# A change to a kernel

A Trainium2 kernel in raw Bass. Each change is traced through the code before it is run; then its result is given, and at the end why.

## The inputs

The reference program's inputs, by name, type and shape:

~~~text
L0_attn_x: float32 [8, 512, 256]
L0_attn_Wq: float32 [256, 256]
L0_attn_Wk: float32 [256, 256]
L0_attn_Wv: float32 [256, 256]
L0_attn_Wo: float32 [256, 256]
L0_ffn_wq_gate: int32 [704, 256]
L0_ffn_s_gate: float32 [704]
L0_ffn_wq_up: int32 [704, 256]
L0_ffn_s_up: float32 [704]
L0_ffn_wq_down: int32 [256, 704]
L0_ffn_s_down: float32 [256]
L1_attn_ln_w: float32 [256]
L1_attn_ln_b: float32 [256]
L1_attn_W_in: float32 [256, 1288]
L1_attn_dt_bias: float32 [8]
L1_attn_A_log: float32 [8]
L1_attn_D: float32 [8]
L1_attn_norm_w: float32 [512]
L1_attn_W_out: float32 [512, 256]
L1_attn_fc1_w: float32 [256, 1024]
L1_attn_fc1_b: float32 [1024]
L1_attn_fc2_w: float32 [1024, 256]
L1_attn_fc2_b: float32 [256]
L1_ffn_gate_w: float32 [704, 256]
L1_ffn_up_w: float32 [704, 256]
L1_ffn_down_w: float32 [256, 704]
L1_ffn_gate_s: float32 [704]
L1_ffn_up_s: float32 [704]
L1_ffn_down_s: float32 [256]
~~~

## The kernel

This version passes the check below. Parts that the changes do not touch are left out, as marked.

~~~python
from contextlib import ExitStack
import numpy as np
import concourse.bass as bass
from concourse import mybir
ALU = mybir.AluOpType
ACT = mybir.ActivationFunctionType
F32 = mybir.dt.float32
F16 = mybir.dt.float16
I32 = mybir.dt.int32
P = 128
NB, S, D = 8, 512, 256
KD = D // P
NT = S // P
HID = 704
NPAIR = HID // P
NMIX = NPAIR
NUP = 2 * NPAIR + 1
HALF = P // 2
DI, DXB, NH, HD = 512, 128, 8, 64
NG = 2
GH = NH // NG
INTER = 1024
KI = DI // P
KF = INTER // P
CZ, CX, CDT, CC = 0, DI, DI + 2 * DXB, DI + 2 * DXB + NH
NSMALL = 2 * DXB + NH
WIN = CC + DI
EPS = 1e-5
WS = 64.0
ZERO_POINT = 128.0
DECAY_FLOOR = -110.0
MASKED = -30000.0
SSM_DENOM = float(D) ** 0.5 / S
def at(b, per, k):
    return b * per + k
def plan(names, first):
    count, uses = [0] * 4, {}
    for i, name in enumerate(names):
        uses[name] = (first + i % 4, count[i % 4])
        count[i % 4] += 1
    return uses, {first + j: count[j] for j in range(4)}
QKV_USES = [f"{w}{m}" for m in range(KD) for w in "kvq"]
X_USES = ([f"o{i}" for i in range(NT // 2)] + [f"tr{m}" for m in range(KD)] + [f"up{t}" for t in range(NUP)]
          + [f"dn{i}" for i in range(NT // 2)] + QKV_USES + [f"hs{m}" for m in range(KD)])
SCHED = [("Z", "down"), ("Y", "gate"), ("Y", "proj"), ("X", "out"), ("Y", "decays"), ("Y", "seg", 0), ("Y", "seg", 1),
         ("X", "res"), ("Y", "seg", 2), ("Y", "seg", 3), ("Y", "fc1"), ("X", "tr"), ("Y", "fc2"), ("Y", "pairs", 0), ("Y", "pairs", 1),
         ("X", "up", 0, 3), ("Y", "chunk", 0), ("X", "up", 3, 4), ("Y", "pairs", 2), ("X", "up", 4, 5),
         ("Y", "turned", 0), ("Y", "chunk", 1), ("X", "up", 5, 6), ("Y", "pairs", 3), ("X", "up", 6, 8),
         ("Y", "turned", 1), ("Y", "chunk", 2), ("X", "up", 8, 11), ("Y", "turned", 2), ("Y", "chunk", 3),
         ("X", "down"), ("W", "split"), ("X", "sum", 0), ("X", "sum", 1), ("Y", "turned", 3), ("Y", "out"),
         ("W", "qkv", 0), ("W", "vh", 0), ("Y", "norm"), ("X", "hat"), ("W", "qkv", 1), ("Y", "tr"), ("X", "tr2"),
         ("W", "vh", 1), ("Y", "up", 0, 11),
         ("X", "hs"), ("X", "x2")]
EXACT = ("up0", "dn0", "up1", "dn1")
EXACT_TURN = {("X", "up", 0, 3): "up0", ("X", "up", 5, 6): "dn0", ("X", "down"): "up1", ("X", "sum", 1): "dn1",
              ("X", "tr2"): None}
HIGH_TURN = {("Y", "proj"): "dn0", ("X", "out"): "win", ("X", "res"): "fc1", ("X", "up", 3, 4): "wout",
             ("X", "up", 4, 5): "up1", ("X", "up", 6, 8): "fc2", ("X", "up", 8, 11): "dn1"}
LOW_TURN = {("Y", "proj"): "dn0", ("X", "res"): "win", ("X", "up", 0, 3): "fc1", ("X", "up", 4, 5): "wout",
            ("X", "up", 5, 6): "up1", ("X", "up", 8, 11): "fc2", ("X", "down"): "dn1"}
LAST_X = SCHED[:SCHED.index(("X", "up", 8, 11))] + [
    ("X", "up", 8, 9), ("Y", "turned", 2), ("Y", "chunk", 3), ("X", "up", 9, 11), ("Y", "turned", 3), ("Y", "out"),
    ("X", "down"), ("Y", "norm"), ("Y", "tr"), ("X", "sum", 0), ("Y", "up", 0, 2), ("X", "sum", 1), ("Y", "up", 2, 6),
    ("X", "hat"), ("Y", "up", 6, 11), ("X", "tr2"), ("X", "hs"), ("X", "x2")]
Y_PARTS = {"down": lambda: [f"dn{i}" for i in range(NT // 2)],
           "proj": lambda: [f"sm{i}" for i in range(NT)] + ["bt"] + [f"ct{j}" for j in range(GH)],
           "gate": lambda: [f"z{i}" for i in range(NT)], "decays": lambda: ["cum"],
           "seg": lambda c: [f"seg{c}_{g}" for g in range(NG)], "pairs": lambda c: [f"g{c}_{g}" for g in range(NG)],
           "chunk": lambda c: [f"yi{c}"] + ([f"yx{c}"] if c else []) + ([f"ds{c}"] if c < NT - 1 else []),
           "turned": lambda c: [f"ty{c}"], "fc1": lambda: [f"f{t}" for t in range(KF)],
           "fc2": lambda: [f"m{i}" for i in range(NT // 2)], "out": lambda: [f"o{i}" for i in range(NT // 2)],
           "norm": lambda: [],
           "tr": lambda: [f"tq{m}" for m in range(KD)], "up": lambda a, e: [f"up{t}" for t in range(a, e)]}
Y_USES = []
for ch, kind, *arg in [s for s in SCHED if s[0] == "Y"] + [s for s in SCHED if s[0] == "Z"]:
    Y_USES += Y_PARTS[kind](*arg)
XU, XN = plan(X_USES, 0)
QKV_COUNT = {k: sum(XU[u][0] == k for u in QKV_USES) for k in range(4)}
YU, YN = plan(Y_USES, 4)
USES = {"X": (XU, XN), "Y": (YU, YN)}
WEIGHTS = [
    ("wqkv", KD, 3 * D, False, WS), ("wo", KD, D, False, WS), ("up0", KD, NUP * P, True, 1.0),
    ("dn0", NPAIR + 1, D, True, 1.0), ("win", KD, WIN, False, WS), ("fc1", KD, INTER, False, WS),
    ("wout", KI, D, False, WS), ("up1", KD, NUP * P, False, 1.0), ("fc2", KF, D, False, WS),
    ("dn1", NPAIR + 1, D, False, 1.0)]
WIDX = {w[0]: i for i, w in enumerate(WEIGHTS)}
WIDE = ("up0", "win", "up1")
STAGE = max(k * c for n, k, c, _, _ in WEIGHTS if n in WIDE)
def same_stage_before(i):
    users = [j for j in range(i) if (WEIGHTS[j][0] in WIDE) == (WEIGHTS[i][0] in WIDE)]
    return users[-1] + 1 if users else 0
COLS = {"lnw": KD, "lnb": KD, "fc1b": KF, "normw": KI, "sup0": NUP, "sup1": NUP}
ROWS = {"dtb": NH, "alog": NH, "dskip": NH, "sdn0": D, "sdn1": D, "fc2b": D}
def starts(sizes):
    ends = np.cumsum([0] + list(sizes.values())).tolist()
    return dict(zip(sizes, ends))
def build(nc, ins, out):
    with ExitStack() as ctx:
        def sb(name, shape, dt=F32):
            return ctx.enter_context(nc.sbuf_tensor(name, shape, dt))
        def sem(name):
            return ctx.enter_context(nc.semaphore(name))
        bank = [ctx.enter_context(nc.psum_tensor(f"bank{i}", [P, 512], F32)) for i in range(8)]
        full = [sem(f"full{i}") for i in range(8)]
        hi = {n: sb(f"{n}_hi", [P, k, c], F16) for n, k, c, _, _ in WEIGHTS}
        lo = {n: sb(f"{n}_lo", [P, k, c], F16) for n, k, c, _, _ in WEIGHTS}
        decay = sb("decay", [P, (NT + 1) * NH * P])
        def stage(n, k, c):
            return decay[:, 0:k * c] if n in WIDE else decay[:, STAGE:STAGE + k * c]
        cols, rows = sb("cols", [P, sum(COLS.values())]), sb("rows", [P, sum(ROWS.values())])
        col = {n: cols[:, c:c + COLS[n]] for n, c in starts(COLS).items()}
        row = {n: rows[:, c:c + ROWS[n]] for n, c in starts(ROWS).items()}
        ident = sb("ident", [P, P])
        allone = sb("allone", [P, P])
        upto = sb("upto", [P, P])
        after = sb("after", [P, P])
        upto16, after16 = sb("upto16", [P, P], F16), sb("after16", [P, P], F16)
        negid = sb("negid", [P, P], F16)
        past = sb("past", [P, GH, P], F16)
        spare = sb("spare", [P, 1])
        rest = sb("rest", [P, len(EXACT)])
        all_exact = sb("all_exact", [1, 1], I32)
        half = sb("half", [P, NT])
        eps, ws2_di, ws2_eps = sb("eps", [P, NT]), sb("ws2_di", [P, NT]), sb("ws2_eps", [P, NT])
        zero_point = sb("zero_point", [P, 1])
        normws = sb("normws", [P, KI])
        aneg = sb("aneg", [P, NH])
        xt = sb("xt", [P, KD, S])
        xn = sb("xn", [P, NT, D])
        xh, xl = sb("xh", [P, KD, S], F16), sb("xl", [P, KD, S], F16)
        ksb = sb("ksb", [P, KD, S])
        kv = sb("kv", [P, S])
        vh32 = ksb
# ... lines 134 to 136 left out
        bT = sb("bT", [P, S])
        cT = sb("cT", [P, GH, S])
        hs32 = cT[:, 0:KD, :]
        xbn = sb("xbn", [P, NT, 2 * DXB])
        zs = sb("zs", [P, NT, DI])
# ... lines 142 to 146 left out
        E = decay[:, 0:NT * NH * P].rearrange("p (c h t) -> p c h t", c=NT, h=NH)
        Rh, Rl = ([decay[:, (2 * k + i) * NH * P // 2:(2 * k + i + 1) * NH * P // 2].bitcast(F16).rearrange(
            "p (h t) -> p h t", h=NH) for k in (NT - 1, NT)] for i in range(2))
        ah, al = sb("ah", [P, NT, NH], F16), sb("al", [P, NT, NH], F16)
        xdt = sb("xdt", [P, 2, NH, HD])
        xw = sb("xw", [P, NH, HD])
        st = sb("st", [P, NG, GH, HD])
        yy = sb("yy", [P, 2, DI])
        sq = sb("sq", [P, DI], F16)
        ss = sb("ss", [P, NT])
        rmsv, rms = sb("rmsv", [P, NT]), sb("rms", [P, NT])
        ygh, ygl = sb("ygh", [P, KI, S], F16), sb("ygl", [P, KI, S], F16)
        wide_h, wide_l = sb("wide_h", [P, KF, S], F16), sb("wide_l", [P, KF, S], F16)
        glh, gll = wide_h, wide_l
        F = {}
        for ch in "XY":
            F[ch] = dict(
                r=sb(f"r{ch}", [P, NT, D]), xa=sb(f"xa{ch}", [P, NT, D]),
                stats=sb(f"stats{ch}", [P, NT, 6]), mv=sb(f"mv{ch}", [P, NT, 2]),
                ve=sb(f"ve{ch}", [P, NT]), rs=sb(f"rs{ch}", [P, NT]),
                th=xh if ch == "X" else hsh, tl=xl if ch == "X" else hsl,
                sg=sb(f"sg{ch}", [P, S]), h32=sb(f"h32{ch}", [P, 2, S]), hh=wide_h, hl=wide_l)
        gl32 = F["Y"]["h32"]
        vx, rx2, vy, hsc, twice = (sb(n, [P, NT]) for n in ("vx", "rx2", "vy", "hsc", "twice"))
        hat = F["X"]["xa"]
        yout = sb("yout", [P, NT, D])
        w_in = [sem("w_in_wide"), sem("w_in_narrow")]
        rows_in = sem("rows_in")
        w_hi, w_lo = sem("w_hi"), sem("w_lo")
        consts, masks, aneg_done, normws_done, zp_done = (
            sem(n) for n in ("consts", "masks", "aneg_done", "normws_done", "zp_done"))
        rest_done, exact_summed, exact_done = sem("rest_done"), sem("exact_summed"), sem("exact_done")
        xt_in, xn_in, stored = sem("xt_in"), sem("xn_in"), sem("stored")
        xh_done, xl_done, k_done, kv_done, cum_done, vh_done, vhh_done, vhl_done = (
            sem(n) for n in ("xh_done", "xl_done", "k_done", "kv_done", "cum_done", "vh_done", "vhh_done", "vhl_done"))
        C = {ch: {n: sem(f"{n}_{ch}") for n in (
            "part", "r", "stats", "mv", "ve", "rs", "xa", "th", "tl", "sg", "h", "hh", "hl")} for ch in "XY"}
        (rx2_done, vx_done, vxe_done, vy_done, hsc_done, twice_done, hat_done, x2_done, x2b_done, hs_done, hsh_done,
         hsl_done, bT_done, cT_done, xbn_done, dtz_done, z_done, absz_done, e_done, u_done, l_done, dt_step, dt_done,
         dta_done, a_done, ah_done, al_done, decs_done, Rh_done, Rl_done, E_done, W_done, xdt_done, xw_done, st_step, st_done, dx_done, yi_done,
         yb_done, y_done, yg_done, ss_done, rms_step, rms_done, ygh_done, ygl_done, gl_done, glh_done, gll_done,
         m_done, yhalf_done, yout_done) = (sem(n) for n in (
             "rx2_done vx_done vxe_done vy_done hsc_done twice_done hat_done x2_done x2b_done hs_done hsh_done "
             "hsl_done bT_done cT_done xbn_done dtz_done z_done absz_done e_done u_done l_done dt_step dt_done "
             "dta_done a_done ah_done al_done decs_done Rh_done Rl_done E_done W_done xdt_done xw_done st_step st_done dx_done yi_done "
             "yb_done y_done yg_done ss_done rms_step rms_done ygh_done ygl_done gl_done glh_done gll_done "
             "m_done yhalf_done yout_done").split())
        RN = {"X": NT, "Y": NT}
        release = {"X": {}, "Y": {}}
        for m in range(KD):
            release["X"].update({f"k{m}": (k_done, KD, m + 1), f"v{m}": (kv_done, KD, m + 1),
                                 f"q{m}": (vh_done, KD, m + 1), f"tr{m}": (C["X"]["tl"], KD, m + 1),
                                 f"hs{m}": (hs_done, KD, m + 1)})
            release["Y"][f"tq{m}"] = (C["Y"]["tl"], KD, m + 1)
        for ch in "XY":
            for t in range(2 * NPAIR):
                release[ch][f"up{t}"] = (C[ch]["h" if t % 2 else "sg"], NPAIR + 1, t // 2 + 1)
            release[ch][f"up{2 * NPAIR}"] = (C[ch]["h"], NPAIR + 1, NPAIR + 1)
            for i in range(NT // 2):
# ... lines 206 to 221 left out
        def wait_before(eng, signal, b, per, k):
            if not isinstance(b, int) or b:
                eng.wait_ge(signal, at(b, per, k - per))
        def filled(eng, ch, name, b):
            k, n = USES[ch][0][name]
            value = at(b, USES[ch][1][k], n + 1)
            if name in QKV_USES:
                value = at(b, XN[k], n + 1 - XN[k])
                if isinstance(b, int) and b == 0:
                    value = 1 + [u for u in QKV_USES if XU[u][0] == k].index(name)
            if ch == "X" and not (name in QKV_USES and isinstance(b, int) and b == 0):
                value = value + QKV_COUNT[k]
                if isinstance(b, int) and b == NB - 1 and name.startswith("hs"):
                    value -= QKV_COUNT[k]
            eng.wait_ge(full[k], value)
            return bank[k]
        def use(ch, name):
            return USES[ch][0][name][0]
        def per_engine(eng, phases):
            def turn(bw, bx, by, bz, sched=SCHED):
                for step in sched:
                    ch, kind, *arg = step
                    b = {"W": bw, "X": bx, "Y": by, "Z": bz}[ch]
                    if b is not None and (ch, kind) in phases:
                        phases[ch, kind](b, *arg)
                    if isinstance(bx, int) and bx == 0:
                        if "weight" in phases and step in phases["weights at"]:
                            phases["weight"](phases["weights at"][step])
                        if "rest" in phases and step in EXACT_TURN:
                            phases["rest"](EXACT_TURN[step])
            def turns():
                turn(2, 1, 0, None)
                with eng.Fori(2, NB - 1) as i:
                    turn(i + 1, i, i - 1, i - 2)
                turn(None, NB - 1, NB - 2, NB - 3, LAST_X)
                turn(None, None, NB - 1, NB - 2)
                turn(None, None, None, NB - 1)
            for step in SCHED:
                if step[0] == "W" and step[:2] in phases:
                    phases[step[:2]](0, *step[2:])
                if step == ("W", "qkv", 0) and "weight" in phases:
                    phases["weight"]("up0")
            turn(1, 0, None, None)
            if "both ways" in phases:
                phases["both ways"](turns)
            else:
                turns()
        block = ctx.enter_context(nc.Block())
        @block.sync
        def _(sp):
            def load_xt(b):
                wait_before(sp, xl_done, b, 1, 1)
                sp.dma_start(xt[:], ins["xt"][bass.ds(b, 1)].rearrange("o (k p) s -> (o p) k s", p=P)).then_inc(xt_in, 16)
            def load_xn(b):
                wait_before(sp, C["X"]["r"], b, RN["X"], NT // 2)
                sp.dma_start(xn[:], ins["x"][bass.ds(b, 1)].rearrange("o (i p) d -> (o p) i d", p=P)).then_inc(xn_in, 16)
            def load_x(b):
                load_xt(b)
                load_xn(b)
            def store(b):
                sp.wait_ge(yout_done, b + 1)
                sp.dma_start(out[bass.ds(b, 1)].rearrange("o (i p) d -> (o p) i d", p=P), yout[:]).then_inc(stored, 16)
            for i, (n, k, c, integer, _) in enumerate(WEIGHTS):
                if same_stage_before(i):
                    sp.wait_ge(w_lo, same_stage_before(i))
                dst = stage(n, k, c)
                sp.dma_start(dst.bitcast(I32) if integer else dst, ins[n]).then_inc(w_in[n not in WIDE], 16)
                if n == "wqkv":
                    load_xt(0)
                if n == "wo":
                    load_xn(0)
                if n == "up0":
                    sp.dma_start(cols[:], ins["cols"]).then_inc(rows_in, 16)
                    sp.dma_start(rows[:], ins["rows"].partition_broadcast(P)).then_inc(rows_in, 16)
                if n == "win":
                    load_x(1)
            load_x(2)
            with sp.Fori(3, NB) as b:
                load_x(b)
                store(b - 3)
            for b in range(NB - 3, NB):
                store(b)
            sp.wait_ge(stored, 16 * NB + 1)
        @block.tensor
        def _(pe):
            def fill(ch, name, b):
                k, n = USES[ch][0][name]
                names = [u for u, (bank_, _) in USES[ch][0].items() if bank_ == k]
                ahead = lambda u: int(ch == "X" and u in QKV_USES)
                for back in range(1, len(names) + 1):
                    before = names[(n - back) % len(names)]
                    batch = b - ahead(name) + ahead(before) - (back > n)
                    turn_ = b - ahead(name) - (back > n)
                    if not isinstance(b, int) or (0 <= batch < NB and (turn_ >= 0 or turn_ == -1 and ahead(before))):
                        signal, per, which = release[ch][before]
                        pe.wait_ge(signal, at(batch, per, which))
                        break
                return bank[k]
            skipped = set()
            def three(dst, lh, ll, rh, rl, first=True, last=True, shared=False):
                passes = [(lh, rh)] + ([(lh, rl)] if rl is not None else []) + ([(ll, rh)] if ll is not None else [])
                for n, (a, c) in enumerate(passes):
                    end = nc.tensor.matmul(dst, a, c, start=first and n == 0, stop=last and n == len(passes) - 1,
                                           skip_group_check=shared)
                return end
            def low_part(w, *where):
                return None if w in skipped else lo[w][where]
            def product(dst, lh, ll, rh, rl, tiles, ready=None):
                for n, k in enumerate(tiles):
                    if ready:
                        ready(k)
                    last = three(dst, lh(k), ll(k), rh(k), rl(k), n == 0, n == len(tiles) - 1)
                return last
            def chan_tile(dst, w, c0, act_h, act_l, m=P, ready=None):
                return product(dst, lambda k: hi[w][:, k, c0:c0 + m], lambda k: low_part(w, slice(0, P), k, slice(c0, c0 + m)),
                               lambda k: act_h[:, k, :], lambda k: act_l[:, k, :], range(KD), ready)
            def tok_tile(dst, i, act_h, act_l, w, c0, n, tiles):
                return product(dst, lambda k: act_h[:, k, i * P:(i + 1) * P], lambda k: act_l[:, k, i * P:(i + 1) * P],
                               lambda k: hi[w][:, k, c0:c0 + n], lambda k: low_part(w, slice(0, P), k, slice(c0, c0 + n)),
                               tiles)
            def transposes(ch, b, names, src):
                for m in range(KD):
                    dst = fill(ch, names[m], b)
                    for i in range(NT):
                        last = nc.tensor.transpose(dst[:, i * P:(i + 1) * P], src[:, i, m * P:(m + 1) * P], ident[:])
                    last.then_inc(full[use(ch, names[m])], 1)
            def qkv(b, m):
                pe.wait_ge(xl_done, at(b, 1, 1))
                for w, c0 in (("k", D), ("v", 2 * D), ("q", 0)):
                    dst = fill("X", f"{w}{m}", b)
                    chan_tile(dst[:], "wqkv", c0 + m * P, xh, xl).then_inc(full[use("X", f"{w}{m}")], 1)
            def two_rows(dst, pair, a_h, a_l, w, k, end):
                for j in range(2):
# ... lines 355 to 367 left out
            def rows_of_two(dst, pair, a_h, a_l, w, tiles, ready):
                for k in range(tiles):
                    ready(k)
                    last = two_rows(dst, pair, a_h, a_l, w, k, k == tiles - 1)
                return last
            def attn_out(b):
                if isinstance(b, int) and b == 0:
                    pe.wait_ge(w_lo, WIDX["wo"] + 1)
                for i in range(NT // 2):
                    dst = fill("X", f"o{i}", b)
                    rows_of_two(dst, i, vhh, vhl, "wo", KD, lambda k: pe.wait_ge(vhl_done, at(b, KD, k + 1))
                                ).then_inc(full[use("X", f"o{i}")], 1)
            def x_tr(b):
                pe.wait_ge(C["X"]["xa"], at(b, 1, 1))
                transposes("X", b, ["tr0", "tr1"], F["X"]["xa"])
            def up(ch, w):
                def go(b, a, e):
                    if isinstance(b, int) and b == 0:
                        pe.wait_ge(w_lo, WIDX[w] + 1)
                    for t in range(a, e):
                        dst = fill(ch, f"up{t}", b)
                        chan_tile(dst[:], w, t * P, F[ch]["th"], F[ch]["tl"],
                                  ready=(lambda k: pe.wait_ge(C[ch]["tl"], at(b, KD, k + 1))) if t == 0 else None
                                  ).then_inc(full[use(ch, f"up{t}")], 1)
                return go
            def down(ch, w, b, i):
                if isinstance(b, int) and b == 0:
                    pe.wait_ge(w_lo, WIDX[w] + 1)
                dst = fill(ch, f"dn{i}", b)
                rows_of_two(dst, i, F[ch]["hh"], F[ch]["hl"], w, NPAIR + 1,
                            lambda k: pe.wait_ge(C[ch]["hl"], at(b, NPAIR + 1, k + 1))).then_inc(
                    full[use(ch, f"dn{i}")], 1)
            def x_down(b):
                for i in range(NT // 2):
                    down("X", "dn0", b, i)
            def z_down(b):
                if isinstance(b, int) and b == 0:
                    pe.wait_ge(w_lo, WIDX["dn1"] + 1)
                f = F["Y"]
                dst = [fill("Y", f"dn{i}", b) for i in range(NT // 2)]
# ... lines 408 to 413 left out
            def x_tr2(b):
                pe.wait_ge(hat_done, at(b, 1, 1))
                transposes("X", b, ["hs0", "hs1"], hat)
            def proj(b):
                for i in range(NT):
                    dst = fill("Y", f"sm{i}", b)
                    tok_tile(dst[:, 0:NSMALL], i, hsh, hsl, "win", CX, NSMALL, range(KD)).then_inc(
                        full[use("Y", f"sm{i}")], 1)
                dst = fill("Y", "bt", b)
                chan_tile(dst[:], "win", CX + DXB, hsh, hsl).then_inc(full[use("Y", "bt")], 1)
                for j in range(GH):
                    dst = fill("Y", f"ct{j}", b)
                    chan_tile(dst[:], "win", CC + j * P, hsh, hsl).then_inc(full[use("Y", f"ct{j}")], 1)
            def decays(b):
                dst = fill("Y", "cum", b)
                pe.wait_ge(a_done, at(b, 1, 1))
                av = aexp[:].rearrange("p c h -> p (c h)")
                nc.tensor.matmul(dst[:, 0:NT * NH], upto[:], av, start=True, stop=True)
                nc.tensor.matmul(dst[:, NT * NH:2 * NT * NH], allone[:], av, start=True, stop=True)
                nc.tensor.matmul(dst[:, 2 * NT * NH:3 * NT * NH], after[:], av, start=True, stop=True).then_inc(
                    full[use("Y", "cum")], 1)
            def gate(b):
                if isinstance(b, int) and b == 0:
                    pe.wait_ge(w_lo, len(WEIGHTS))
                pe.wait_ge(hsl_done, at(b, KD, KD))
                for i in range(NT):
                    dst = fill("Y", f"z{i}", b)
                    tok_tile(dst[:], i, hsh, hsl, "win", CZ, DI, range(KD)).then_inc(full[use("Y", f"z{i}")], 1)
            def seg(b, c):
                for g in range(NG):
# ... lines 444 to 448 left out
                    nc.tensor.matmul(dst[:], after16[:], Rl[c % 2][:, group, :], start=False, stop=False)
                    nc.tensor.matmul(dst[:], negid[:], past[:], start=False, stop=True).then_inc(
                        full[use("Y", f"seg{c}_{g}")], 1)
            def pairs(b, c):
                tok_part = slice(c * P, (c + 1) * P)
                for g in range(NG):
# ... lines 455 to 458 left out
                    part = slice(g * HD, (g + 1) * HD)
                    nc.tensor.matmul(dst[:], bT[part, tok_part], cT[part, :, tok_part], start=True, stop=True).then_inc(
                        full[use("Y", f"g{c}_{g}")], 1)
            def chunk(b, c):
# ... lines 463 to 484 left out
            def turned(b, c):
                dst = fill("Y", f"ty{c}", b)
                pe.wait_ge(yg_done, at(b, NT, c + 1))
                for k in range(KI):
                    last = nc.tensor.transpose(dst[:, k * P:(k + 1) * P], yy[:, c % 2, k * P:(k + 1) * P], ident[:])
                last.then_inc(full[use("Y", f"ty{c}")], 1)
            def fc1(b):
                for t in range(KF):
                    dst = fill("Y", f"f{t}", b)
                    chan_tile(dst[:], "fc1", t * P, hsh, hsl).then_inc(full[use("Y", f"f{t}")], 1)
            def fc2(b):
                for i in range(NT // 2):
                    dst = fill("Y", f"m{i}", b)
                    rows_of_two(dst, i, glh, gll, "fc2", KF, lambda k: pe.wait_ge(gll_done, at(b, KF, k + 1))
                                ).then_inc(full[use("Y", f"m{i}")], 1)
            def y_out(b):
                for i in range(NT):
                    dst = fill("Y", f"o{i // 2}", b) if i % 2 == 0 else dst
                    pe.wait_ge(ygl_done, at(b, NT, i + 1))
                    last = tok_tile(dst[:, i % 2 * D:(i % 2 + 1) * D], i, ygh, ygl, "wout", 0, D, range(KI))
                    if i % 2:
                        last.then_inc(full[use("Y", f"o{i // 2}")], 1)
            def y_tr(b):
                pe.wait_ge(C["Y"]["xa"], at(b, 1, 1))
                transposes("Y", b, ["tq0", "tq1"], F["Y"]["xa"])
            def rest_sum(name):
                if name is not None:
                    return
                pe.wait_ge(rest_done, len(EXACT))
                for n in range(len(EXACT)):
                    last = nc.tensor.matmul(bank[4][:, 0:1], allone[:], rest[:, n:n + 1], start=n == 0,
                                            stop=n == len(EXACT) - 1)
                last.then_inc(exact_summed, 1)
            def both_ways(turns):
                pe.wait_ge(exact_done, 1)
                yes = pe.value_load(all_exact[:], min_val=0, max_val=1)
                with pe.If(yes):
                    skipped.update(EXACT)
                    turns()
                    skipped.clear()
                with pe.Else():
                    turns()
            pe.wait_ge(masks, 7)
            pe.wait_ge(w_lo, WIDX["wqkv"] + 1)
            per_engine(pe, {
                "rest": rest_sum, "both ways": both_ways,
                ("W", "qkv"): qkv, ("X", "out"): attn_out, ("X", "tr"): x_tr, ("X", "up"): up("X", "up0"),
                ("X", "down"): x_down, ("X", "tr2"): x_tr2, ("Y", "proj"): proj, ("Y", "gate"): gate,
                ("Y", "decays"): decays, ("Y", "seg"): seg, ("Y", "pairs"): pairs, ("Y", "chunk"): chunk,
                ("Y", "turned"): turned, ("Y", "fc1"): fc1, ("Y", "fc2"): fc2, ("Y", "out"): y_out,
                ("Y", "tr"): y_tr, ("Y", "up"): up("Y", "up1"), ("Z", "down"): z_down})
        @block.scalar
        def _(act):
            def weight(name):
                i = WIDX[name]
                n, k, c, integer, scale = WEIGHTS[i]
                act.wait_ge(w_in[n not in WIDE], 16 * sum((w[0] in WIDE) == (n in WIDE) for w in WEIGHTS[:i + 1]))
                src, dst = stage(n, k, c), hi[n][:].rearrange("p k c -> p (k c)")
                if n == "wout":
                    act.wait_ge(normws_done, 1)
                    for kk in range(KI):
                        last = nc.scalar.activation(hi[n][:, kk, :], src[:, kk * c:(kk + 1) * c], ACT.Copy,
                                                    scale=normws[:, kk:kk + 1])
                elif integer:
                    act.wait_ge(zp_done, 1)
                    last = nc.scalar.activation(dst, src.bitcast(I32), ACT.Identity, bias=zero_point[:], scale=scale)
                else:
                    last = nc.scalar.activation(dst, src, ACT.Copy, scale=scale)
                last.then_inc(w_hi, 1)
            def rest_of(name):
                if name is None:
                    return
                n = EXACT.index(name)
                act.wait_ge(w_lo, WIDX[name] + 1)
                if n:
                    act.wait_ge(rest_done, n)
                flat = lo[name][:].rearrange("p k c -> p (k c)")
                scratch = zs[:].rearrange("p c d -> p (c d)").bitcast(F16)[:, 0:flat.shape[-1]]
                nc.scalar.activation(scratch, flat, ACT.Square, accum_out=rest[:, n:n + 1]).then_inc(rest_done, 1)
            def split(b):
                act.wait_ge(xt_in, at(b, 16, 16))
                nc.scalar.copy(xh[:], xt[:]).then_inc(xh_done, 1)
            def qkv(b, m):
                src = filled(act, "X", f"k{m}", b)
                nc.scalar.activation(ksb[:, m, :], src[:], ACT.Copy, scale=WS ** -2).then_inc(k_done, 1)
            def vh(b, m):
                act.wait_ge(vh_done, at(b, KD, m + 1))
                nc.scalar.copy(vhh[:, m, :], vh32[:, m, :]).then_inc(vhh_done, 1)
            def split_tr(ch, names):
                def go(b):
                    for m in range(KD):
                        src = filled(act, ch, names[m], b)
                        nc.scalar.copy(F[ch]["th"][:, m, :], src[:]).then_inc(C[ch]["th"], 1)
                return go
            def up(ch, scales):
                def go(b, a, e):
                    f = F[ch]
                    for t in range(a, e):
                        p0, p1 = (0, P) if t < 2 * NPAIR else (HALF, P)
                        pair = t // 2 if t < 2 * NPAIR else NPAIR
                        if t % 2 == 0:
                            src = filled(act, ch, f"up{t}", b)
                            if pair:
                                act.wait_ge(C[ch]["h"], at(b, NPAIR + 1, pair))
                            if t < 2 * NPAIR:
                                nc.scalar.activation(f["sg"][:], src[:], ACT.Silu,
                                                     scale=col[scales][:, t:t + 1]).then_inc(C[ch]["sg"], 1)
                            else:
                                nc.scalar.activation(f["sg"][HALF:P, :], src[0:HALF, :], ACT.Silu,
                                                     scale=col[scales][0:HALF, t:t + 1]).then_inc(C[ch]["sg"], 1)
                        if t % 2 or t == 2 * NPAIR:
                            act.wait_ge(C[ch]["h"], at(b, NPAIR + 1, pair + 1))
                            nc.scalar.copy(f["hh"][p0:P, pair, :], f["h32"][p0:P, pair % 2, :]).then_inc(C[ch]["hh"], 1)
                return go
            def x_tr2(b):
                for m in range(KD):
                    src = filled(act, "X", f"hs{m}", b)
                    nc.scalar.activation(hs32[:, m, :], src[:], ACT.Identity, bias=col["lnb"][:, m:m + 1],
                                         scale=col["lnw"][:, m:m + 1]).then_inc(hs_done, 1)
            def proj(b):
                for i in range(NT):
                    src = filled(act, "Y", f"sm{i}", b)
                    nc.scalar.activation(xbn[:, i, :], src[:, 0:2 * DXB], ACT.Copy, scale=1 / WS).then_inc(xbn_done, 1)
                act.preload_act_table_set("natural_log_exp_and_others")
                src = filled(act, "Y", "bt", b)
                nc.scalar.activation(bT[:], src[:], ACT.Copy, scale=1 / WS).then_inc(bT_done, 1)
                for j in range(GH):
                    if j == 0:
                        act.wait_ge(absz_done, at(b, 1, 1))
                        nc.scalar.activation(dte[:], dta[:], ACT.Exp, scale=-1.0).then_inc(e_done, 1)
                    if j == 1:
                        act.wait_ge(u_done, at(b, 1, 1))
                        nc.scalar.activation(dtl[:], dtu[:], ACT.Ln).then_inc(l_done, 1)
                    src = filled(act, "Y", f"ct{j}", b)
                    nc.scalar.activation(cT[:, j, :], src[:], ACT.Copy, scale=1 / WS).then_inc(cT_done, 1)
            def decays(b):
                src = filled(act, "Y", "cum", b)
                nc.scalar.activation(decs[:].rearrange("p w c h -> p (w c h)"), src[:, 0:3 * NT * NH], ACT.Exp).then_inc(
                    decs_done, 1)
            def gate(b):
                for i in range(NT):
                    src = filled(act, "Y", f"z{i}", b)
                    nc.scalar.activation(zs[:, i, :], src[:], ACT.Silu, scale=1 / WS).then_inc(z_done, 1)
            def seg(b, c):
                for g in range(NG):
                    src = filled(act, "Y", f"seg{c}_{g}", b)
                    nc.scalar.activation(E[:, c, g * GH:(g + 1) * GH, :].rearrange("p h t -> p (h t)"), src[:],
                                         ACT.Exp).then_inc(E_done, 1)
            def turned(b, c):
                act.wait_ge(yg_done, at(b, NT, c + 1))
                if c:
                    act.wait_ge(ss_done, at(b, NT, c))
                nc.scalar.activation(sq[:], yy[:, c % 2, :], ACT.Square, accum_out=ss[:, c:c + 1]).then_inc(ss_done, 1)
                src = filled(act, "Y", f"ty{c}", b)
                nc.scalar.copy(ygh[:, :, c * P:(c + 1) * P], src[:].rearrange("p (k t) -> p k t", k=KI)).then_inc(
                    ygh_done, 1)
            def fc1(b):
                for t in range(KF):
                    src = filled(act, "Y", f"f{t}", b)
                    if t >= 2:
                        act.wait_ge(gll_done, at(b, KF, t - 1))
                    nc.scalar.activation(gl32[:, t % 2, :], src[:], ACT.Gelu_apprx_tanh, bias=col["fc1b"][:, t:t + 1],
                                         scale=1 / WS).then_inc(gl_done, 1)
            weight("wqkv")
            split(0)
            weight("wo")
            act.wait_ge(rows_in, 16 * 2)
            nc.scalar.activation(aneg[:], row["alog"][:], ACT.Exp).then_inc(aneg_done, 1)
            per_engine(act, {
# ... lines 654 to 659 left out
        def _(dve):
# ... lines 661 to 665 left out
            for tile, value in ((half, -0.5), (eps, EPS), (ws2_di, WS ** 2 / DI), (ws2_eps, WS ** 2 * EPS)):
                v.memset(tile[:], value).then_inc(consts, 1)
            def weight(name):
                i = WIDX[name]
                n, k, c, integer, scale = WEIGHTS[i]
                src, high, low_ = stage(n, k, c), hi[n], lo[n]
                dve.wait_ge(w_hi, i + 1)
                if n == "wout":
                    for kk in range(KI):
                        last = v.scalar_tensor_tensor(out=low_[:, kk, :], in0=src[:, kk * c:(kk + 1) * c],
                                                      scalar=normws[:, kk:kk + 1], in1=high[:, kk, :],
                                                      op0=ALU.mult, op1=ALU.subtract)
                else:
                    last = v.scalar_tensor_tensor(out=low_[:].rearrange("p k c -> p (k c)"),
                                                  in0=src.bitcast(I32) if integer else src,
                                                  scalar=-ZERO_POINT if integer else scale,
                                                  in1=high[:].rearrange("p k c -> p (k c)"),
                                                  op0=ALU.add if integer else ALU.mult, op1=ALU.subtract)
                last.then_inc(w_lo, 1)
            def low(out, src, high):
                return v.tensor_tensor(out, src, high, ALU.subtract)
# ... lines 687 to 696 left out
            def normed(ch, out, scale, done):
                f = F[ch]
                for i in range(NT):
                    last = v.tensor_scalar(out[:, i, :], f["r"][:, i, :], f["mv"][:, i, 0:1], scale[:, i:i + 1],
                                           ALU.subtract, ALU.mult)
                last.then_inc(done, 1)
            def split(b):
                dve.wait_ge(xh_done, at(b, 1, 1))
                low(xl[:], xt[:], xh[:]).then_inc(xl_done, 1)
# ... lines 706 to 730 left out
            def split_tr(ch, names):
                def go(b):
                    for m in range(KD):
                        dve.wait_ge(C[ch]["th"], at(b, KD, m + 1))
                        low(F[ch]["tl"][:, m, :], bank[use(ch, names[m])][:], F[ch]["th"][:, m, :]).then_inc(
                            C[ch]["tl"], 1)
                return go
            def up(ch, scales):
# ... lines 739 to 752 left out
                return go
            def down(ch, scale_row, b, i):
                f = F[ch]
                src = filled(dve, ch, f"dn{i}", b)
# ... lines 757 to 762 left out
            def z_down(b):
                for i in range(NT // 2):
                    down("Y", "sdn1", b, i)
                norm_stats("Y", b, 1)
                dve.wait_ge(C["Y"]["rs"], at(b, 2, 2))
                dve.wait_ge(stored, at(b, 16, 1))
                normed("Y", yout, F["Y"]["rs"], yout_done)
            def x_sum(b, i):
                down("X", "sdn0", b, i)
                if i:
                    norm_stats("X", b, 1)
            def x_hat(b):
                dve.wait_ge(hsc_done, at(b, 1, 1))
                normed("X", hat, hsc, hat_done)
            def x_x2(b):
                dve.wait_ge(twice_done, at(b, 1, 1))
                normed("X", x2, twice, x2_done)
            def x_hs(b):
                for m in range(KD):
                    dve.wait_ge(hs_done, at(b, KD, m + 1))
                    v.tensor_copy(hsh[:, m, :], hs32[:, m, :]).then_inc(hsh_done, 1)
                    dve.wait_ge(hsh_done, at(b, KD, m + 1))
                    low(hsl[:, m, :], hs32[:, m, :], hsh[:, m, :]).then_inc(hsl_done, 1)
            def proj(b):
                for i in range(NT):
                    src = filled(dve, "Y", f"sm{i}", b)
# ... lines 789 to 792 left out
                v.scalar_tensor_tensor(out=dta[:], in0=dtz[:], scalar=-1.0, in1=dtz[:], op0=ALU.mult,
                                       op1=ALU.max).then_inc(absz_done, 1)
                dve.wait_ge(e_done, at(b, 1, 1))
                v.tensor_scalar(dtu[:], dte[:], 1.0, None, ALU.add).then_inc(u_done, 1)
# ... lines 797 to 803 left out
                dve.wait_ge(l_done, at(b, 1, 1))
                v.tensor_tensor(dtq[:], dtq[:], dtl[:], ALU.max).then_inc(dt_step, 1)
                dve.wait_ge(dt_step, at(b, 9, 4))
                v.tensor_tensor(dtq[:], dtq[:], dtd[:], ALU.min).then_inc(dt_step, 1)
# ... lines 808 to 817 left out
                v.scalar_tensor_tensor(out=dt[:].rearrange("p c h -> p (c h)"), in0=dtz[:], scalar=0.0, in1=dtq[:],
                                       op0=ALU.max, op1=ALU.add).then_inc(dt_done, 1)
                dve.wait_ge(dt_done, at(b, 1, 1))
                v.tensor_tensor(dta[:].rearrange("p (c h) -> p c h", c=NT), dt[:],
                                aneg[:].unsqueeze(1).to_broadcast([P, NT, NH]), ALU.mult).then_inc(dta_done, 1)
                dve.wait_ge(dta_done, at(b, 1, 1))
                v.tensor_scalar(aexp[:].rearrange("p c h -> p (c h)"), dta[:], DECAY_FLOOR, None, ALU.max).then_inc(
                    a_done, 1)
                dve.wait_ge(a_done, at(b, 1, 1))
# ... lines 827 to 831 left out
            def seg(b, c):
                if c < NT - 2:
                    exponents(b, c + 2)
            def exponents(b, c):
                for n in range(NG):
                    group = slice(n * GH, (n + 1) * GH)
                    if c >= 2:
                        filled(dve, "Y", f"seg{c - 2}_{n}", b)
                    dve.wait_ge(al_done, at(b, 1, 1))
                    v.tensor_tensor(Rl[c % 2][:, group, :], al[:, c, group].unsqueeze(2).to_broadcast([P, GH, P]),
                                    upto16[:].unsqueeze(1).to_broadcast([P, GH, P]), ALU.mult).then_inc(Rl_done, 1)
            def pairs(b, c):
                for g in range(NG):
                    src = filled(dve, "Y", f"g{c}_{g}", b)
                    dve.wait_ge(E_done, at(b, NT * NG, c * NG + g + 1))
                    w = E[:, c, g * GH:(g + 1) * GH, :].rearrange("p h t -> p (h t)")
                    v.tensor_tensor(w, src[:], w, ALU.mult).then_inc(W_done, 1)
# ... lines 849 to 878 left out
            def turned(b, c):
                dve.wait_ge(ygh_done, at(b, NT, c + 1))
                tok_part = slice(c * P, (c + 1) * P)
                low(ygl[:, :, tok_part], bank[use("Y", f"ty{c}")][:].rearrange("p (k t) -> p k t", k=KI),
                    ygh[:, :, tok_part]).then_inc(ygl_done, 1)
            def fc1(b):
                for t in range(KF):
                    dve.wait_ge(gl_done, at(b, KF, t + 1))
                    v.tensor_copy(glh[:, t, :], gl32[:, t % 2, :]).then_inc(glh_done, 1)
            def fc2(b):
                dve.wait_ge(x2b_done, at(b, 1, 1))
                for i in range(NT // 2):
                    src = filled(dve, "Y", f"m{i}", b)
                    x2p = x2[:, 2 * i:2 * i + 2, :].rearrange("p i d -> p (i d)")
                    v.scalar_tensor_tensor(out=x2p, in0=src[:], scalar=1 / WS, in1=x2p, op0=ALU.mult,
                                           op1=ALU.add).then_inc(m_done, 1)
# ... lines 895 to 905 left out
            def y_norm(b):
                f = F["Y"]
                dve.wait_ge(C["Y"]["rs"], at(b, 2, 1))
                normed("Y", f["xa"], f["rs"], C["Y"]["xa"])
            def exact(name):
                if name is None:
                    dve.wait_ge(exact_summed, 1)
                    v.tensor_scalar(all_exact[:], bank[4][0:1, 0:1], 0.0, None, ALU.is_equal).then_inc(exact_done, 1)
# ... lines 914 to 917 left out
            dve.wait_ge(rows_in, 16 * 2)
            v.tensor_scalar(normws[:], col["normw"][:], WS, None, ALU.mult).then_inc(normws_done, 1)
            dve.wait_ge(aneg_done, 1)
            v.tensor_scalar(aneg[:], aneg[:], -1.0, None, ALU.mult).then_inc(aneg_done, 1)
# ... lines 922 to 930 left out
        def _(pool):
            g = nc.gpsimd
            for tile, value in ((ident, 0.0), (upto, 1.0), (after, 1.0), (upto16, 1.0), (after16, 1.0), (negid, 0.0),
                                (past, 1.0)):
                g.memset(tile[:], value).then_inc(consts, 1)
            pool.wait_ge(consts, 13)
            g.affine_select(out=ident[:], in_=ident[:], pattern=[[-1, P]], compare_op=ALU.not_equal, fill=1.0, base=0,
# ... lines 938 to 950 left out
            def inv_root(ch, b, turn):
                f, c = F[ch], C[ch]
                pool.wait_ge(c["mv"], at(b, 2, turn + 1))
                g.tensor_tensor(f["ve"][:], f["mv"][:, :, 1], eps[:], ALU.add).then_inc(c["ve"], 1)
                pool.wait_ge(c["ve"], at(b, 2, turn + 1))
                g.tensor_tensor(f["rs"][:], f["ve"][:], half[:], ALU.pow).then_inc(c["rs"], 1)
            def vh(b, m):
                pool.wait_ge(vhh_done, at(b, KD, m + 1))
                g.tensor_tensor(vhl[:, m, :], vh32[:, m, :], vhh[:, m, :], ALU.subtract).then_inc(vhl_done, 1)
# ... lines 960 to 992 left out
            def x_x2(b):
                pool.wait_ge(x2_done, at(b, 1, 1))
                g.tensor_tensor(x2[:], x2[:], row["fc2b"][:].unsqueeze(1).to_broadcast([P, NT, D]), ALU.add).then_inc(
                    x2b_done, 1)
            def proj(b):
                for c in range(2):
                    exponents(b, c)
            def seg(b, c):
                if c < NT - 2:
                    exponents(b, c + 2)
            def exponents(b, c):
                for n in range(NG):
                    group = slice(n * GH, (n + 1) * GH)
                    if c >= 2:
                        filled(pool, "Y", f"seg{c - 2}_{n}", b)
                    pool.wait_ge(ah_done, at(b, 1, 1))
                    g.tensor_tensor(Rh[c % 2][:, group, :], ah[:, c, group].unsqueeze(2).to_broadcast([P, GH, P]),
                                    upto16[:].unsqueeze(1).to_broadcast([P, GH, P]), ALU.mult).then_inc(Rh_done, 1)
# ... lines 1011 to 1034 left out
            def chunk(b, c):
                pool.wait_ge(z_done, at(b, NT, c + 1))
                if c:
                    pool.wait_ge(y_done, at(b, NT - 1, c))
                else:
                    pool.wait_ge(yi_done, at(b, NT, 1))
                g.tensor_tensor(yy[:, c % 2, :], yy[:, c % 2, :], zs[:, c, :], ALU.mult).then_inc(yg_done, 1)
            def turned(b, c):
# ... lines 1043 to 1049 left out
                g.tensor_tensor(rms[:], rms[:], half[:], ALU.pow).then_inc(rms_done, 1)
            def fc1(b):
                for t in range(KF):
                    pool.wait_ge(glh_done, at(b, KF, t + 1))
                    g.tensor_tensor(gll[:, t, :], gl32[:, t % 2, :], glh[:, t, :], ALU.subtract).then_inc(gll_done, 1)
            per_engine(pool, {
# ... lines 1056 to 1059 left out
def ktiles(w):
    k, c = w.shape
    if k % P:
        w = np.concatenate([w, w[k // P * P:]])
    return np.ascontiguousarray(w.reshape(-1, P, c).transpose(1, 0, 2)).reshape(P, -1)
def up_order(gate, up):
    parts = []
    for t in range(NPAIR):
        parts += [gate[t * P:(t + 1) * P], up[t * P:(t + 1) * P]]
    return np.concatenate(parts + [gate[NPAIR * P:], up[NPAIR * P:]])
def columns(v):
    return np.ascontiguousarray(v.reshape(-1, P).T)
def kernel(**inputs):
# ... lines 1073 to 1075 left out
    win = a["L1_attn_W_in"]
# ... lines 1077 to 1080 left out
        "wqkv": ktiles(np.concatenate([a["L0_attn_Wq"].T, a["L0_attn_Wk"].T, a["L0_attn_Wv"].T], axis=1)),
        "wo": ktiles(a["L0_attn_Wo"].T),
        "up0": ktiles(up_order(a["L0_ffn_wq_gate"], a["L0_ffn_wq_up"]).T), "dn0": ktiles(a["L0_ffn_wq_down"].T),
        "win": ktiles(np.concatenate([z, x, bp, dt_, cp], axis=1)), "fc1": ktiles(a["L1_attn_fc1_w"]),
        "wout": ktiles(a["L1_attn_W_out"]), "fc2": ktiles(a["L1_attn_fc2_w"]),
        "up1": ktiles(up_order(a["L1_ffn_gate_w"], a["L1_ffn_up_w"]).T), "dn1": ktiles(a["L1_ffn_down_w"].T),
# ... lines 1087 to 1092 left out
    ins = {n: nc.dram_tensor(f"in_{n}", v.shape, mybir.dt.from_np(v.dtype), kind="ExternalInput").ap()
           for n, v in arrays.items()}
    out = nc.dram_tensor("out", (NB, S, D), F32, kind="ExternalOutput").ap()
# ... lines 1096 to 1099 left out
~~~

## The check

Each version is built for the chip and then run in the instruction-level simulator with its race detector on. The run must end, and the outputs must be finite and agree with the reference within bounds. A version can fail by a data race, a semaphore race, a deadlock, NaN or inf, wrong values, a read of memory that it has not written, or a refusal by the build. The simulator fills memory that was never written with NaN and refuses most reads of bytes that still belong to an earlier tile.

## Change 1, to the kernel above

~~~diff
--- before.py
+++ after.py
@@ -52,12 +52,12 @@
          ("W", "vh", 1), ("Y", "up", 0, 11),
          ("X", "hs"), ("X", "x2")]
 EXACT = ("up0", "dn0", "up1", "dn1")
-EXACT_TURN = {("X", "up", 0, 3): "up0", ("X", "up", 5, 6): "dn0", ("X", "down"): "up1", ("X", "sum", 1): "dn1",
+EXACT_TURN = {("X", "up", 4, 5): "up0", ("X", "up", 6, 8): "dn0", ("X", "up", 8, 11): "dn1", ("X", "down"): "up1",
               ("X", "tr2"): None}
-HIGH_TURN = {("Y", "proj"): "dn0", ("X", "out"): "win", ("X", "res"): "fc1", ("X", "up", 3, 4): "wout",
-             ("X", "up", 4, 5): "up1", ("X", "up", 6, 8): "fc2", ("X", "up", 8, 11): "dn1"}
-LOW_TURN = {("Y", "proj"): "dn0", ("X", "res"): "win", ("X", "up", 0, 3): "fc1", ("X", "up", 4, 5): "wout",
-            ("X", "up", 5, 6): "up1", ("X", "up", 8, 11): "fc2", ("X", "down"): "dn1"}
+HIGH_TURN = {("Y", "proj"): "dn0", ("X", "out"): "win", ("X", "tr"): "fc1", ("X", "up", 0, 3): "dn1",
+             ("X", "up", 3, 4): "wout", ("X", "up", 5, 6): "up1", ("X", "up", 8, 11): "fc2"}
+LOW_TURN = {("Y", "proj"): "dn0", ("X", "res"): "win", ("X", "up", 0, 3): "fc1", ("X", "up", 3, 4): "dn1",
+            ("X", "up", 5, 6): "wout", ("X", "up", 6, 8): "up1", ("X", "down"): "fc2"}
 LAST_X = SCHED[:SCHED.index(("X", "up", 8, 11))] + [
     ("X", "up", 8, 9), ("Y", "turned", 2), ("Y", "chunk", 3), ("X", "up", 9, 11), ("Y", "turned", 3), ("Y", "out"),
     ("X", "down"), ("Y", "norm"), ("Y", "tr"), ("X", "sum", 0), ("Y", "up", 0, 2), ("X", "sum", 1), ("Y", "up", 2, 6),
@@ -81,14 +81,13 @@
 WEIGHTS = [
     ("wqkv", KD, 3 * D, False, WS), ("wo", KD, D, False, WS), ("up0", KD, NUP * P, True, 1.0),
     ("dn0", NPAIR + 1, D, True, 1.0), ("win", KD, WIN, False, WS), ("fc1", KD, INTER, False, WS),
-    ("wout", KI, D, False, WS), ("up1", KD, NUP * P, False, 1.0), ("fc2", KF, D, False, WS),
-    ("dn1", NPAIR + 1, D, False, 1.0)]
+    ("dn1", NPAIR + 1, D, False, 1.0), ("wout", KI, D, False, WS), ("up1", KD, NUP * P, False, 1.0),
+    ("fc2", KF, D, False, WS)]
 WIDX = {w[0]: i for i, w in enumerate(WEIGHTS)}
-WIDE = ("up0", "win", "up1")
-STAGE = max(k * c for n, k, c, _, _ in WEIGHTS if n in WIDE)
-def same_stage_before(i):
-    users = [j for j in range(i) if (WEIGHTS[j][0] in WIDE) == (WEIGHTS[i][0] in WIDE)]
-    return users[-1] + 1 if users else 0
+STAGES = [("up0", "win", "up1"), ("wqkv", "wo", "dn0", "fc1", "wout", "fc2"), ("dn1",)]
+STAGE_OF = {n: i for i, names in enumerate(STAGES) for n in names}
+WIDE = max(k * c for n, k, c, _, _ in WEIGHTS if STAGE_OF[n] == 0)
+LOADS = ["wqkv", "wo", "up0", "dn0", "dn1", "win", "fc1", "wout", "up1", "fc2"]
 COLS = {"lnw": KD, "lnb": KD, "fc1b": KF, "normw": KI, "sup0": NUP, "sup1": NUP}
 ROWS = {"dtb": NH, "alog": NH, "dskip": NH, "sdn0": D, "sdn1": D, "fc2b": D}
 def starts(sizes):
@@ -106,7 +105,8 @@
         lo = {n: sb(f"{n}_lo", [P, k, c], F16) for n, k, c, _, _ in WEIGHTS}
         decay = sb("decay", [P, (NT + 1) * NH * P])
         def stage(n, k, c):
-            return decay[:, 0:k * c] if n in WIDE else decay[:, STAGE:STAGE + k * c]
+            start, tile = [(0, decay[:]), (WIDE, decay[:]), (0, cT[:].rearrange("p j s -> p (j s)"))][STAGE_OF[n]]
+            return tile[:, start:start + k * c]
         cols, rows = sb("cols", [P, sum(COLS.values())]), sb("rows", [P, sum(ROWS.values())])
         col = {n: cols[:, c:c + COLS[n]] for n, c in starts(COLS).items()}
         row = {n: rows[:, c:c + ROWS[n]] for n, c in starts(ROWS).items()}
@@ -170,7 +170,7 @@
         vx, rx2, vy, hsc, twice = (sb(n, [P, NT]) for n in ("vx", "rx2", "vy", "hsc", "twice"))
         hat = F["X"]["xa"]
         yout = sb("yout", [P, NT, D])
-        w_in = [sem("w_in_wide"), sem("w_in_narrow")]
+        w_in = [sem("w_in_wide"), sem("w_in_narrow"), sem("w_in_c")]
         rows_in = sem("rows_in")
         w_hi, w_lo = sem("w_hi"), sem("w_lo")
         consts, masks, aneg_done, normws_done, zp_done = (
@@ -281,11 +281,13 @@
             def store(b):
                 sp.wait_ge(yout_done, b + 1)
                 sp.dma_start(out[bass.ds(b, 1)].rearrange("o (i p) d -> (o p) i d", p=P), yout[:]).then_inc(stored, 16)
-            for i, (n, k, c, integer, _) in enumerate(WEIGHTS):
-                if same_stage_before(i):
-                    sp.wait_ge(w_lo, same_stage_before(i))
+            for n in LOADS:
+                _, k, c, integer, _ = WEIGHTS[WIDX[n]]
+                before = STAGES[STAGE_OF[n]][:STAGES[STAGE_OF[n]].index(n)]
+                if before:
+                    sp.wait_ge(w_lo, WIDX[before[-1]] + 1)
                 dst = stage(n, k, c)
-                sp.dma_start(dst.bitcast(I32) if integer else dst, ins[n]).then_inc(w_in[n not in WIDE], 16)
+                sp.dma_start(dst.bitcast(I32) if integer else dst, ins[n]).then_inc(w_in[STAGE_OF[n]], 16)
                 if n == "wqkv":
                     load_xt(0)
                 if n == "wo":
@@ -538,7 +540,7 @@
             def weight(name):
                 i = WIDX[name]
                 n, k, c, integer, scale = WEIGHTS[i]
-                act.wait_ge(w_in[n not in WIDE], 16 * sum((w[0] in WIDE) == (n in WIDE) for w in WEIGHTS[:i + 1]))
+                act.wait_ge(w_in[STAGE_OF[n]], 16 * (STAGES[STAGE_OF[n]].index(n) + 1))
                 src, dst = stage(n, k, c), hi[n][:].rearrange("p k c -> p (k c)")
                 if n == "wout":
                     act.wait_ge(normws_done, 1)
@@ -597,6 +599,8 @@
                             nc.scalar.copy(f["hh"][p0:P, pair, :], f["h32"][p0:P, pair % 2, :]).then_inc(C[ch]["hh"], 1)
                 return go
             def x_tr2(b):
+                if isinstance(b, int) and b == 0:
+                    act.wait_ge(w_lo, WIDX["dn1"] + 1)
                 for m in range(KD):
                     src = filled(act, "X", f"hs{m}", b)
                     nc.scalar.activation(hs32[:, m, :], src[:], ACT.Identity, bias=col["lnb"][:, m:m + 1],
~~~

### Trace

1. The diff, hunk by hunk.
- `EXACT_TURN`: the `rest` steps move. up0 goes to X up 4-5, dn0 to X up 6-8, dn1 to X up 8-11, up1 to X down, and the sum stays at X tr2. Touches `rest`, `rest_done`, and the scratch in `zs`.
- `HIGH_TURN` and `LOW_TURN`: the splits move, with dn1 now ahead of wout. Touches `w_hi`, `w_lo`.
- `WEIGHTS`: dn1 becomes index 6, wout 7, up1 8, fc2 9. `STAGES`, `STAGE_OF`, an integer `WIDE` and `LOADS` replace `same_stage_before`.
- `stage`: dn1 is staged in `cT`, the others in `decay`.
- `w_in`: a third semaphore, `w_in_c`.
- Sync queue: loads go in `LOADS` order, each waiting on `w_lo` for its predecessor in the same stage.
- Scalar `weight`: the `w_in` wait is counted by position in `STAGES`.
- Scalar `x_tr2`: a wait on `w_lo` for dn1 at b = 0.

2. Sizes. up0 and up1 take 2·11·128 = 2816 columns and win takes 2·1288 = 2576, so `WIDE` = 2816. The narrow maximum is 2048 (fc1, fc2), ending at 4864, while `decay` has 5·8·128 = 5120. dn1 takes 6·256 = 1536 columns, and `cT` viewed flat has 4·512 = 2048, also F32. All fit. The only new allocation is one semaphore.

3. Does the split order match the new indices? In SCHED order `HIGH_TURN` gives dn0 (Y proj), win (X out), fc1 (X tr), dn1 (X up 0-3), wout (3-4), up1 (5-6), fc2 (8-11). After wqkv, wo and up0, these are indices 3, 4, 5, 6, 7, 8, 9. `LOW_TURN` gives dn0, win (X res), fc1 (X up 0-3), dn1 (3-4), wout (5-6), up1 (6-8), fc2 (X down): the same order. So `dve.wait_ge(w_hi, i + 1)` and every `w_lo` threshold of `WIDX + 1` name the right weight.

4. Loads, in queue order. wqkv has no wait. wo waits `w_lo` ≥ 1. up0 has no wait. dn0 waits ≥ 2. dn1 has no wait. win waits ≥ 3 (up0), fc1 ≥ 4 (dn0), wout ≥ 6 (fc1), up1 ≥ 5 (win), fc2 ≥ 8 (wout). Each low split consumes its stage after the high split, through `w_hi`, so each reload is ordered after both readers. Could a load sit behind its own consumer? After win comes `load_x(1)`, whose `load_xn` waits for `C["X"]["r"]` of batch 0. fc1's high split is now at X tr, later than X res, so fc1's load has no cycle there in the printed order; the residual's increments are in omitted lines.

5. `w_in` thresholds. Stage 0: up0 16, win 32, up1 48. Stage 1: wqkv 16, wo 32, dn0 48, fc1 64, wout 80, fc2 96. Stage 2: dn1 16. Each load in stages 0 and 1 is issued only after its predecessor was consumed, so increments of two loads on one semaphore never mix. The Trainium skill on DMA says that only the full count of 16 shows that the data landed, and that two DMAs in flight sharing a semaphore can fill each other's count. That situation does not arise here.

6. Who else touches `cT` while dn1 is staged? `hs32` is `cT[:, 0:KD, :]`, written by Scalar in `x_tr2`. The added line `act.wait_ge(w_lo, WIDX["dn1"] + 1)` waits for 7. `w_lo` reaches 7 only when the Vector split of dn1 is complete, and that split waited for the high split. dn1's low split sits at X up 3-4, ahead of X tr2. The overwrite is ordered. Writes of cT in `proj` for b = 0 come after `hs32` was written.

7. The `rest` calls on Scalar. The wait in `rest_of` is:
`n = EXACT.index(name)`, then `act.wait_ge(w_lo, WIDX[name] + 1)`, then `if n: act.wait_ge(rest_done, n)`.
EXACT is unchanged: `("up0", "dn0", "up1", "dn1")`, so n is 0, 1, 2, 3. In the passing code the SCHED positions of up0, dn0, up1, dn1 were X up 0-3, X up 5-6, X down and X sum 1, the same order as EXACT. The count therefore always equalled n.

8. The same run by hand with the new map, in `turn(1, 0, None, None)` where bx = 0:
- X up 4-5: up0, n = 0, no `rest_done` wait. `w_lo` ≥ 3 is met. `rest_done` becomes 1.
- X up 6-8: dn0, n = 1, waits for 1, `w_lo` ≥ 4. `rest_done` becomes 2.
- X up 8-11: `weight("fc2")` goes first. It needs `w_in[1]` ≥ 96, and the load needs `w_lo` ≥ 8, given by wout's low split at X up 5-6. It passes. Then dn1, n = 3: `w_lo` ≥ 7 is met, but `act.wait_ge(rest_done, 3)` finds 2.
- X down: up1, n = 2, would raise the count to 3.

9. Could anything else raise `rest_done` to 3? The printed increment is the one on the Square activation, `then_inc(rest_done, 1)`, in the Scalar block. The Tensor block only waits, with `pe.wait_ge(rest_done, len(EXACT))`. The third increment belongs to up1, at X down, which SCHED places after X up 8-11. It is issued by the same Scalar stream, behind the unmet wait. The Trainium skill on the architecture gives each engine one instruction stream of its own, so the later activation cannot overtake the wait. Scalar stops for good. The Scalar phase table is left out, but `rest_of` is the only function there with a use for the "rest" key.

10. Consequences. Scalar never reaches X tr2, so `hs_done` gets no increment and the Vector step `x_hs` stays waiting. `exact_summed` needs `rest_done` = 4, so Tensor waits in `rest_sum`, `exact_done` is never raised, and `both_ways` does not start. Nothing is stored, and Sync remains in its waits.

11. Remaining places. The scratch is `zs` viewed as F16: 4096 columns against 2816 needed, so no overrun. The column `rest[:, 3:4]` for dn1 is separate from the others. Does the moved `rest` race with `zs`? The first `gate` belongs to the Y channel of batch 0, a later turn on the same engine, and Tensor reaches it only after `exact_done`. No race arises before the stop.

12. Weighing. Stages, load order, split order and the `cT` overlay are consistent. The `rest` order and the threshold taken from `EXACT.index` disagree: a count of 3 is demanded where only 2 can exist, on every schedule. The forecast is a hang of the Scalar stream in the first turn, with the other engines piling up behind it.

Verdict before the run: it deadlocks (chance of passing: 2 in 100).

### Result

The version deadlocked.

~~~text
DeadlockException: Deadlock detected!
simulate(): machine quiescent with 31 timeline(s) still parked — deadlock:
  core 0 I-373: parked on SemWait { wait: SyncWait { sync_type: semaphore, id: 126, ant_name: Some("xl_done"), wait_mode: sem_ge_imm, wait_value: Some(2), wait_reg: None }, receive_overhead_ns: 12 }
  core 0 I-7148: parked on SemWait { wait: SyncWait { sync_type: semaphore, id: 119, ant_name: Some("rest_done"), wait_mode: sem_ge_imm, wait_value: Some(3), wait_reg: None }, receive_overhead_ns: 8 }
  core 0 I-78: parked on SemWait { wait: SyncWait { sync_type: semaphore, id: 126, ant_name: Some("xl_done"), wait_mode: sem_ge_imm, wait_value: Some(2), wait_reg: None }, receive_overhead_ns: 0 }
  core 0 I-8036: parked on SemWait { wait: SyncWait { sync_type: semaphore, id: 125, ant_name: Some("xh_done"), wait_mode: sem_ge_imm, wait_value: Some(2), wait_reg: None }, receive_overhead_ns: 7 }
[cut]
~~~

## Trying a fix

Step 8 found it: I-7148 is parked on rest_done at 3, the count taken from dn1's index in EXACT while up1's Square comes later. The cut message shows xh_done and xl_done at 2, batch 1's split behind it. EXACT must follow the new turns; its index also picks the column.

~~~diff
--- before.py
+++ after.py
@@ -52,5 +52,5 @@
          ("W", "vh", 1), ("Y", "up", 0, 11),
          ("X", "hs"), ("X", "x2")]
-EXACT = ("up0", "dn0", "up1", "dn1")
+EXACT = ("up0", "dn0", "dn1", "up1")
 EXACT_TURN = {("X", "up", 4, 5): "up0", ("X", "up", 6, 8): "dn0", ("X", "up", 8, 11): "dn1", ("X", "down"): "up1",
               ("X", "tr2"): None}
~~~

The Square calls now run as up0, dn0, dn1, up1 with waits of none, 1, 2, 3, each met by its predecessor. The w_lo counts of 7 and 9 are reached at X up 3-4 and X up 6-8. The sum is symmetric in its four columns, and no storage grows. The remaining risk is a left-out use of EXACT's order or a hidden overlap on cT or decay; the printed waits order both, so a pass is expected. Chance of passing: 91 in 100.

The patched version passed the check.

The pass confirms that the new order of `EXACT` is enough for the deadlock; the patched version was not run on a chip. The patch cures the fault: each threshold again equals the count of earlier Squares. It gives up no overlap and no part of the change, and the code shows no other place to mend. The cause's "`xh_done` and `xl_done` at 2" are values demanded, not reached.

## Why change 1 failed

The rule comes from the code: `rest_of` takes its threshold from `EXACT.index(name)`, so a call's index must not exceed the number of `rest` calls issued before it on Scalar. Before the change `EXACT` and `EXACT_TURN` had the same order, which protected these lines. The Trainium skill on the architecture adds that each engine has its own instruction stream. A chip would hang too, by that reasoning (not run).

The trace in hindsight. The forecast was right. Step 8 decided it, with steps 7 and 9.

Step 1 is false in one detail: it lists up1 among the `rest` steps that move, but up1's entry was at `("X", "down")` before the change too.

Step 10 is false in two places. "Tensor waits in `rest_sum`": `("W", "qkv", 0)` comes before `("X", "tr2")`, and `qkv(1, 0)` needs `xl_done` at 2, so Tensor stops there. "the Vector step `x_hs` stays waiting": `split(1)` comes earlier, after `("X", "down")`, and waits for `xh_done` at 2, so Vector stops there.

Step 9 leaned on the left-out Scalar phase table, and step 4 left the residual's increments open. The message shows that the run got past `load_x(1)`: the `rest_done` wait was reached, and the fc2 split ahead of it needs a load that Sync issues after `load_x(1)`. The patched version passed with that placement unchanged.

To carry over. When a schedule map is reordered, list the calls in the new order and compare each wait threshold taken from a tuple's index with the number of increments that can arrive while the wait is unmet: those issued before it on the same engine, and those of other engines that do not depend on it. Here every increment of `rest_done` is on Scalar, so only the earlier calls count.
